# A change to a kernel

A Trainium2 kernel in Tile for eight cores. Each change is traced through the code before it is run; then its result is given, and at the end why.

## The inputs

From the reference program:

~~~python
kernel_name = 'mk_seq_preln_d1_jaxref_r8_22c363'
~~~

The reference program's inputs, by name, type and shape, before any split over the cores:

~~~text
L0_attn_tokens: bfloat16 [32, 256, 128]
L0_attn_norm_w: bfloat16 [128]
L0_attn_Wq: bfloat16 [128, 1024]
L0_attn_Wkv: bfloat16 [128, 2048]
L0_attn_Wo: bfloat16 [1024, 128]
L0_attn_q_gamma: bfloat16 [16, 64]
L0_attn_k_gamma: bfloat16 [16, 64]
L0_ffn_w1: bfloat16 [512, 128]
L0_ffn_b1: bfloat16 [512]
L0_ffn_w2: bfloat16 [128, 512]
L0_ffn_b2: bfloat16 [128]
~~~

## The kernel

This version passes the check below. Parts that the changes do not touch are left out, as marked.

~~~python
from contextlib import ExitStack
from concourse import mybir
import concourse.bass as bass
from concourse.masks import make_identity
AF = mybir.ActivationFunctionType
ALU = mybir.AluOpType
AX = mybir.AxisListType
BF = mybir.dt.bfloat16
F16 = mybir.dt.float16
F32 = mybir.dt.float32
I32 = mybir.dt.int32
NB = 4
H = 16
SCL = 64.0 / 50.0
CAP = 50.0 / 8.0
EPS_LN = 1e-5
# ... lines 17 to 22 stand in the diff
    def __init__(self, tag, make):
        self.tag, self.make, self.ap, self.left, self.slot = tag, make, None, 0, False
    def __getitem__(self, k):
        return self.ap[k]
class Op:
    pass
class Sched:
    LAT = {"PE": 250.0, "ACT": 180.0, "DVE": 160.0, "POOL": 130.0, "SP": 0.0}
    TURNS = ("raw", "sq", "qk", "v", "R", "tt", "pT", "on", "oT", "hT", "fin", "x2")
    def __init__(self, slots):
        self.ops, self.writer, self.readers = [], {}, {}
        self.slots = dict(slots)
        self.turn = {}
    def buf(self, tag, make):
        b = Buf(tag, make)
        b.ops, b.prev = [], None
        if tag in self.TURNS:
            line = self.turn.setdefault(tag, [])
            if len(line) >= self.slots[tag]:
                b.prev = line[len(line) - self.slots[tag]]
            line.append(b)
        return b
# ... lines 45 to 51 stand in the diff
        deps = list(after)
        for k in r:
            deps.append(self.writer[k])
            self.readers.setdefault(k, []).append(o)
        for k in w:
            if k in self.writer:
                deps.append(self.writer[k])
                deps += [x for x in self.readers.get(k, []) if x is not o]
            self.writer[k] = o
            self.readers[k] = []
        o.deps = [d for d in deps if d is not o]
        o.start = o.end = None
        for b in bufs:
            b.left += 1
            b.ops.append(o)
        self.ops.append(o)
        return o
    def lat(self, d, o):
        return self.LAT[d.eng] * (0.8 if d.eng == o.eng else 1.0)
    def path(self):
# ... lines 72 to 77 left out
        left = {o: 0 for o in self.ops}
# ... lines 79 to 83 left out
        ready = [o for o in self.ops if left[o] == 0]
        n = 0
        while ready:
            o = ready.pop()
            n += 1
            dur = o.dur(3e4) if callable(o.dur) else o.dur
            o.path = dur + max([self.lat(o, s) + s.path for s in out[o]], default=0.0)
            for d in o.after:
                if d in left:
                    left[d] -= 1
                    if left[d] == 0:
                        ready.append(d)
        assert n == len(self.ops), "the ops form a loop"
    def plan(self):
# ... lines 98 to 139 stand in the diff
            free[o.eng] = o.end
            for b in o.bufs:
# ... lines 142 to 149 stand in the diff
    def fill(self, order):
        if self.filler is None:
# ... lines 152 to 163 stand in the diff
            while o.start - last > 250 and last < end:
                t1 = min(o.start, last + 900)
                have = sum(c for t, c in done if t > last - self.TICK)
                span(last + 1, self.DENSE - have, t1)
                last = t1
            done.append((o.start, getattr(o.dur, "cols", 0.0)))
            last = max(last, o.end)
        return sorted(order + more, key=lambda o: o.start)
    filler = None
    def run(self):
# ... lines 174 to 178 left out
def pe(cols, n=1, rows=1.0):
    d = lambda t: cols * 0.53 + 4 * n
    d.cols = cols * rows
    return d
def act_p(n):
    return (n + 61) / 1.2
def act_s(n):
    return (n + 224) / 1.2
def dve(n, rate=1):
    return 66 + n / 0.96 / rate
def pool_tt(n):
    return 160 + 1.87 * n
def kernel(tc, ins, outs):
    nc = tc.nc
# ... lines 193 to 199 stand in the diff
        wk = es.enter_context(tc.tile_pool(name="wk", bufs=2))
        dr = es.enter_context(tc.tile_pool(name="dr", bufs=2, space=bass.MemoryType.DRAM))
# ... lines 202 to 213 stand in the diff
            return cst.tile(shape, dt, name=name)
        x = keep("x", [128, NB, 2, 128])
        wq, wk_raw, wv, wkg, gbc = (keep(n, [128, 1024]) for n in ("wq", "wk_raw", "wv", "wkg", "gbc"))
        gpart = keep("gpart", [128, 2, 8])
        gs = keep("gs", [8, 2, 4, 64])
        gx = keep("gx", [8, 4, 64], F32)
        gz8 = keep("gz8", [8, 4, 64], F32)
        gg = keep("gg", [8, 4, 64])
        nw = keep("nw", [128, 1])
        nwf = keep("nwf", [128, 1], F32)
# ... lines 224 to 230 stand in the diff
        ones1 = keep("ones1", [1, 256])
        wsum0 = keep("wsum0", [128, 2])
        wsum = keep("wsum", [128, 8, 2])
        sel = keep("sel", [8, 4, 8, 64])
        st = keep("st", [128, 8, 6], F32)
        mv = keep("mv", [128, 8, 2], F32)
        xn, xnT = keep("xn", [128, 8, 128]), keep("xnT", [128, 8, 128])
        rs, vv = keep("rs", [128, 8], F32), keep("vv", [128, 8], F32)
        n1 = [keep(f"n1{i}", [128, 8], F32) for i in range(2)]
        n1s = keep("n1s", [128, 8], I32)
        x1 = keep("x1", [128, 8, 128], F32)
        x2T = keep("x2T", [128, 8, 128])
        sg1, sg2, bw1, bw2, w1T, w2T = (keep(n, [128, 4, 128]) for n in ("sg1", "sg2", "bw1", "bw2", "w1T", "w2T"))
        al1, al2 = keep("al1", [128, 4], F32), keep("al2", [128, 1], F32)
        every = keep("every", [128, NB, 8, 256])
        gp, gz, gb = (keep(n, [128, 8], F32) for n in ("gp", "gz", "gb"))
        V, A, P, T, D = nc.vector, nc.scalar, nc.gpsimd, nc.tensor, nc.sync
        wkv_d = ins["L0_attn_Wkv"]
        gq_d, gk_d = ins["L0_attn_q_gamma"], ins["L0_attn_k_gamma"]
        V.memset(gs[:], 0.0)
        D.dma_start(out=x[:, 0], in_=tokens[0].rearrange("(p t) d -> p t d", t=2))
        A.dma_start(out=wq[:, 0:512], in_=ins["L0_attn_Wq"][:, 0:512])
        D.dma_start(out=wk_raw[:, 0:512], in_=wkv_d[:, 0:512])
        P.dma_start(out=nw[:], in_=ins["L0_attn_norm_w"][:].rearrange("(p f) -> p f", f=1))
        for j, d in enumerate((gq_d, gk_d)):
            D.dma_start(out=gs[4:8, j], in_=d[:, :].rearrange("(f h) d -> h f d", f=4))
        make_identity(nc, ident[:])
        D.dma_start(out=wv[:], in_=wkv_d[:, 1024:2048])
        D.dma_start(out=wq[:, 512:1024], in_=ins["L0_attn_Wq"][:, 512:1024])
        D.dma_start(out=wk_raw[:, 512:1024], in_=wkv_d[:, 512:1024])
# ... lines 261 to 267 stand in the diff
        D.dma_start(out=wo[:], in_=ins["L0_attn_Wo"][:, :].rearrange("(c p) d -> p c d", p=128))
        def arrive(key, t):
            o = S.op("SP", 0.0, lambda: None, w=[key])
            o.start, o.end = t, t
            S.ops.remove(o)
# ... lines 273 to 282 stand in the diff
        V.memset(wsum0[:], 0.0)
        V.memset(wsum0[0:64, 0:1], 1.0)
        V.memset(wsum0[64:128, 1:2], 1.0)
        V.memset(wsum[:], 0.0)
        arrive("ident", 1500)
        S.op("DVE", 100, lambda: V.tensor_copy(nwf[:], nw[:]), r=["nw"], w=["nwf"])
        def newton_pool(y, xx, cur, t, iters=2):
            for k in range(iters):
                dst = y if k == iters - 1 else cur
                P.tensor_tensor(t, xx, cur, op=ALU.mult)
                P.tensor_tensor(t, t, cur, op=ALU.mult)
# ... lines 294 to 298 left out
        def newton_dve(y, xx, s, cur, t, iters=2):
            seed_dve(xx, s, cur)
            for k in range(iters):
                dst = y if k == iters - 1 else cur
                V.scalar_tensor_tensor(t, xx, -0.5, cur, op0=ALU.mult, op1=ALU.mult)
                V.tensor_tensor(t, t, cur, op=ALU.mult)
                V.scalar_tensor_tensor(dst, t, 1.5, cur, op0=ALU.add, op1=ALU.mult)
        def norm1(t0, n, fast):
            k = f"n{t0}"
            xk = "x0" if t0 == 0 else "x13"
            sl = slice(t0, t0 + n)
            def f1():
                for t in range(t0, t0 + n):
# ... lines 312 to 318 stand in the diff
                S.op("DVE", 80, lambda: V.reciprocal(rs[:, sl], vv[:, sl]), r=[k + "vv"], w=[k + "rs"])
            else:
                def f2():
                    V.tensor_scalar(vv[:, sl], mv[:, sl, 1], 1.0 + EPS_RMS, EPS_RMS * EPS_LN, op0=ALU.mult, op1=ALU.add)
                    seed_dve(vv[:, sl], n1s[:, sl], n1[0][:, sl])
# ... lines 324 to 330 stand in the diff
                S.op("DVE" if fast else "POOL", 450 if fast else 1000, f3, r=[k + "rs", k + "mv"], w=[f"xn{t}"])
                def f4(t=t, pt=pt):
# ... lines 333 to 339 stand in the diff
            if b not in B:
                B[b] = dict(raw=sb("raw", [128, 8, 2, 256], BF), sq=sb("sq", [128, 8, 2, 256], BF), qk=sb("qk", [128, 8, 2, 256], BF),
                            v=sb("v", [128, 2, H, 65], BF), oT=sb("oT", [128, 2, 8, 128], BF))
            return B[b]
        def tt_op(eng, n, dst, a, b_, **kw):
            e = V if eng == "DVE" else P
            S.op(eng, dve(n, 2) if eng == "DVE" else pool_tt(n), lambda: e.tensor_tensor(dst(), a(), b_(), op=ALU.mult), **kw)
        def evac(eng, n, dst, pt, **kw):
            if eng == "DVE":
                S.op("DVE", dve(n), lambda: V.tensor_copy(dst(), pt[:]), **kw)
            else:
                S.op("ACT", act_p(n), lambda: A.copy(dst(), pt[:]), **kw)
        def proj(b, c, eng, square):
            pb = per_batch(b)
            pt = mm([128, 2, 256])
            wks = wk_raw if b == 0 else wkg
            wkeys = ["w0" if c < 4 else "w1h"] + (["wkg"] if b else [])
            def f():
                for j, w in enumerate((wq, wks)):
                    T.matmul(pt[:, j], w[:, 128 * c:128 * c + 128], flat(xnT[:, 2 * b:2 * b + 2], "p a b -> p (a b)"), start=True, stop=True)
            S.op("PE", pe(512, 2), f, r=[f"xnT{b}"] + wkeys, w=[("pp", b, c)], bufs=[pt, pb["raw"]] + ([pb["sq"]] if square == "ACT" else []))
            raw = lambda: pb["raw"][:, c]
            evac(eng, 512, raw, pt, r=[("pp", b, c)], w=[("raw", b, c)], bufs=[pt, pb["raw"]])
            if square == "ACT":
                S.op("ACT", act_p(512), lambda: A.square(pb["sq"][:, c], pt[:]), r=[("pp", b, c)], w=[("sq", b, c)], bufs=[pt, pb["sq"]])
            else:
                tt_op(square, 512, lambda: pb["sq"][:, c], raw, raw, r=[("raw", b, c)], w=[("sq", b, c)], bufs=[pb["raw"], pb["sq"]])
        def proj_pair(q, eng, squares):
            pb = per_batch(0)
            pt = big([128, 2, 2, 256])
            def f():
                for i in range(2):
                    for j, w in enumerate((wq, wk_raw)):
                        T.matmul(pt[:, i, j], w[:, 256 * q + 128 * i:256 * q + 128 * i + 128], flat(xnT[:, 0:2], "p a b -> p (a b)"), start=True, stop=True)
            keys = [(0, 2 * q), (0, 2 * q + 1)]
            S.op("PE", pe(1024, 4), f, r=["xnT0", "w0" if q < 2 else "w1h"], w=[("pp", 0, q)], bufs=[pt, pb["raw"], pb["sq"]])
            two = slice(2 * q, 2 * q + 2)
            evac(eng, 1024, lambda: pb["raw"][:, two], pt, r=[("pp", 0, q)], w=[("raw",) + k for k in keys], bufs=[pt, pb["raw"]])
            if squares == "ACT":
                S.op("ACT", act_p(1024), lambda: A.square(pb["sq"][:, two], pt[:]), r=[("pp", 0, q)], w=[("sq",) + k for k in keys], bufs=[pt, pb["sq"]])
            else:
                for (b, c), e in zip(keys, squares):
                    raw = lambda c=c: pb["raw"][:, c]
# ... lines 383 to 407 stand in the diff
                    newton_dve(rb[:], sv[:], si[:], sd[:], r[:])
            S.op("DVE", {"ACT": 1, "POOL": 3, "DVE": 9}[how] * (dve(m) + 60), f0, r=[("ss",) + key], w=[("sv",) + key], bufs=[ss])
            last = ("sv",) + key
            if how == "ACT":
                S.op("ACT", act_s(m) - 50, lambda: A.sqrt(sd[:], sv[:]), r=[last], w=[("sd",) + key])
                def f2():
                    with nc.allow_low_precision(reason="bf16 scale"):
                        V.reciprocal(rb[:], sd[:])
                S.op("DVE", 30 + 7.3 * m, f2, r=[("sd",) + key], w=[("rb",) + key])
                last = ("rb",) + key
            elif how == "POOL":
                S.op("POOL", 2 * (3 * pool_tt(m) + 160 + m), lambda: newton_pool(rb[:], sv[:], sd[:], r[:]), r=[last], w=[("rb",) + key])
# ... lines 420 to 428 stand in the diff
            for c in range(n):
                pt = mm([128, 2, 256])
                def f(c=c, pt=pt):
                    for j in range(2):
                        o = 2 * n * j + 2 * c
                        T.matmul(pt[:, j], flat(sel[:, c0 // 2, o:o + 2, :], "p a b -> p (a b)"), rT[:], start=True, stop=True)
                S.op("PE", pe(512, 2), f, r=[("rT", b, c0), f"sel{c0 // 2}"], w=[("bc", b, c0 + c)], bufs=[pt, pb["qk"]])
                S.op("DVE", dve(512), lambda c=c, pt=pt: V.tensor_tensor(pb["qk"][:, c0 + c], pb["raw"][:, c0 + c], pt[:], op=ALU.mult),
                     r=[("bc", b, c0 + c), ("raw", b, c0 + c)], w=[("qk", b, c0 + c)], bufs=[pt, pb["raw"], pb["qk"]])
        def bcast_dma(b, c0, n, rT):
            pb = per_batch(b)
            rd = S.buf("rdram", lambda: dr.tile([32, 256], BF, name="rdram", tag="rdram"))
            R = sb("R", [128, 2, n, 256], BF)
            def f():
                D.dma_start(out=rd[0:4 * n], in_=rT[:])
                for h2 in range(2):
                    src = rd[0:4 * n].rearrange("(c h) t -> h c t", h=2)[h2].unsqueeze(0).to_broadcast([64, 2 * n, 256])
                    (D if h2 == 0 else D).dma_start(out=flat(R[64 * h2:64 * h2 + 64], "p q c t -> p (q c) t"), in_=src)
            S.op("SP", 5000 + 300 * n, f, r=[("rT", b, c0)], w=[("R", b, c0)], bufs=[rd, R])
            for c in range(c0, c0 + n):
                pb["R", c] = (R, c0)
        def scale_sbuf(b, c, eng):
            pb = per_batch(b)
            R, c0 = pb["R", c]
            tt_op(eng, 512, lambda: pb["qk"][:, c], lambda: pb["raw"][:, c], lambda: R[:, :, c - c0],
                  r=[("R", b, c0), ("raw", b, c)], w=[("qk", b, c)], bufs=[pb["raw"], pb["qk"], R])
        def v_tile(b, t, gg_, eng):
            pb = per_batch(b)
            pt = mm([128, 8, 64])
            if (t, gg_) == (0, 0):
                S.op("POOL", 160, lambda: P.memset(pb["v"][:, :, :, 64:65], 1.0), w=[("v1", b)], bufs=[pb["v"]])
            S.op("PE", pe(512), at=9500.0 if b == 0 else 0.0, fn=lambda: T.matmul(flat(pt[:], "p a b -> p (a b)"), xnT[:, 2 * b + t], wv[:, 512 * gg_:512 * gg_ + 512], start=True, stop=True),
                 r=[f"xnT{b}", "wv"], w=[("vp", b, t, gg_)], bufs=[pt, pb["v"]])
            evac(eng, 512, lambda: pb["v"][:, t, 8 * gg_:8 * gg_ + 8, 0:64], pt, r=[("vp", b, t, gg_)], w=[("v", b, t, gg_)], bufs=[pt, pb["v"]])
        chain, schain = [], []
# ... lines 464 to 466 left out
        def unit(b, g):
# ... lines 468 to 471 left out
            for k in range(4):
                c = 4 * g + k
                sp = big([128, 2, 2, 256])
# ... lines 475 to 484 left out
        def values(b, g, it):
            pb = per_batch(b)
            pT = pb["pT", g]
            op = S.buf("op", lambda: opt)
            rd = keep(f"rd{b}{g}{it}", [128, 2, 4], F32)
            on = sb("on", [128, 2, 4, 64], BF)
            tp = mm([128, 4, 128], BF)
            key = (b, g, it)
            def f1():
                for k in range(8):
                    dst = op[:, k // 4, 65 * (k % 4):65 * (k % 4) + 65]
                    for jt in range(2):
                        T.matmul(dst, pT[:, k // 2, k % 2, jt, 128 * it:128 * it + 128], pb["v"][:, jt, 8 * g + k, :], start=(jt == 0), stop=(jt == 1))
            S.op("PE", pe(16 * 70), f1, r=[("pT", b, g), ("v1", b), ("v", b, 0, g), ("v", b, 1, g)], w=[("o",) + key], bufs=[op, pT, pb["v"]])
            o4 = lambda: op[:, :, 0:260].rearrange("p a (h d) -> p a h d", h=4)
            S.op("DVE", 120, lambda: V.reciprocal(rd[:], o4()[:, :, :, 64]), r=[("o",) + key], w=[("rd",) + key], bufs=[op])
            S.op("DVE", dve(512), lambda: V.tensor_tensor(on[:], o4()[:, :, :, 0:64], rd[:].unsqueeze(3).to_broadcast([128, 2, 4, 64]), op=ALU.mult),
                 r=[("rd",) + key], w=[("on",) + key], bufs=[op, on])
            def f2():
                onf = flat(on[:], "p a h d -> p (a h d)")
                for k in range(4):
                    T.transpose(tp[:, k], onf[:, 128 * k:128 * k + 128], ident[:])
            S.op("PE", pe(512), f2, r=[("on",) + key], w=[("tp",) + key], bufs=[on, tp, pb["oT"]])
            S.op("DVE", dve(512, 2), lambda: V.tensor_copy(pb["oT"][:, it, 4 * g:4 * g + 4], tp[:]), r=[("tp",) + key], w=[("oT",) + key], bufs=[tp, pb["oT"]])
        def attn_out(b, eng):
            pb = per_batch(b)
            m2, ve, na, nb_, r2 = (keep(f"{k}{b}", [128, 4], F32) for k in ("m2", "ve", "na", "nb", "r2"))
            s6 = keep(f"s6{b}", [128, 12], F32)
            ni = keep(f"ni{b}", [128, 2], I32)
            x1b = x1[:, 2 * b:2 * b + 2]
            ap = mm([128, 2, 128])
            for it in range(2):
                def f1(it=it):
                    for c in range(8):
                        T.matmul(ap[:, it], pb["oT"][:, it, c], wo[:, c], start=(c == 0), stop=(c == 7))
                S.op("PE", pe(1024), f1, r=[("oT", b, 0, it), ("oT", b, 1, it), "wo"], w=[("ap", b, it)], bufs=[pb["oT"], ap])
            def f2():
                V.tensor_tensor(x1b, ap[:], x[:, b], op=ALU.add)
                for it in range(2):
                    V.bn_stats(s6[:, 6 * it:6 * it + 6], x1[:, 2 * b + it])
                for it in range(2):
                    V.bn_aggr(m2[:, 2 * it:2 * it + 2], s6[:, 6 * it:6 * it + 6])
                V.tensor_scalar(ve[:, 0:2], m2[:, 1:4:2], EPS_LN, None, op0=ALU.add)
                if eng == "POOL":
                    seed_dve(ve[:, 0:2], ni[:], na[:, 0:2])
                else:
                    newton_dve(r2[:, 0:2], ve[:, 0:2], ni[:], na[:, 0:2], nb_[:, 0:2])
            S.op("DVE", 1600 if eng == "POOL" else 2700, f2, r=[("ap", b, 0), ("ap", b, 1)], w=[("r2", b)], bufs=[ap])
# ... lines 533 to 561 stand in the diff
                D.dma_start(out=gbc[:], in_=gd[:].rearrange("f h d -> (f h d)").unsqueeze(0).to_broadcast([128, 1024]))
            S.op("SP", 5500, f4, r=["gg"], w=["gbc"])
            S.op("DVE", dve(1024, 2), lambda: V.tensor_tensor(wkg[:], wk_raw[:], gbc[:], op=ALU.mult), r=["gbc", "w0", "w1h"], w=["wkg"])
            def f5():
                P.tensor_scalar(gpart[:], gpart[:], 1.0, None, op0=ALU.add)
                P.tensor_tensor(gp[:], gpart[:, 0], gpart[:, 1], op=ALU.mult)
                P.tensor_scalar(gz[:], gp[:], 0.0, GMIN, op0=ALU.is_equal, op1=ALU.mult)
                P.tensor_tensor(gb[:], gp[:], gz[:], op=ALU.add)
                P.tensor_tensor(gp[:], gb[:], gb[:], op=ALU.mult)
            S.op("POOL", 1100, f5, r=["gpart"], w=["gp"])
            def f6():
# ... lines 573 to 583 stand in the diff
                    P.tensor_tensor(bw[:], sg[:], sc, op=ALU.mult)
                S.op("POOL", 1300, f, r=[f"al{i}", f"sg{i}"], w=[f"bw{i}"])
                pt = mm([128, 4, 128], BF)
                def f2(bw=bw, pt=pt):
                    for k in range(4):
                        T.transpose(pt[:, k], bw[:, k], ident[:])
                S.op("PE", pe(512), f2, r=[f"bw{i}"], w=[f"bwp{i}"], bufs=[pt])
                S.op("DVE", dve(512, 2), lambda wT=wT, pt=pt: V.tensor_copy(wT[:], pt[:]), r=[f"bwp{i}"], w=[f"wT{i}"], bufs=[pt])
        def ffn(b, after):
            hT = sb("hT", [128, 4, 256], BF)
# ... lines 594 to 603 stand in the diff
                for k in range(2):
                    T.matmul(pt[:, k], ones1[:, 0:128], b2[:], start=True, stop=False)
                    for c in range(4):
                        T.matmul(pt[:, k], hT[:, c, 128 * k:128 * k + 128], w2T[:, c], start=False, stop=(c == 3))
            S.op("PE", pe(1280), f, r=[("hT", b), "wT1", "b12"], w=[("y", b)], bufs=[hT, pt])
            S.op("DVE", 333, lambda: V.tensor_tensor(fin[:], pt[:], x1[:, 2 * b:2 * b + 2], op=ALU.add), r=[("y", b)], w=[("fin", b)], bufs=[fin, pt])
            def f():
                with tc.collective(replica_groups=[list(range(8))], shared_outs=[every[:, b]], sems=1) as cc:
                    (recv,) = cc.sems
                    cc.remote_dma_broadcast_einops(every[:, b], flat(fin[:], "p a b -> p (a b)"), remote_sem=recv, repeat="R p f -> S p R f")
                    cc.wait_inc(recv, 16, acquire=[every[:, b]])
                D.dma_start(out=out.rearrange("(r b) (p t) d -> b p r (t d)", r=8, t=2)[b], in_=every[:, b])
# ... lines 616 to 643 stand in the diff
                    values(b, g, it)
            attn_out(b, "POOL" if b < NB - 1 else "DVE")
        for b in range(NB):
            ffn(b, [last])
        with tc.manual_schedule():
            S.run()
~~~

## The check

Each version is built for the chip and then run in the instruction-level simulator with its race detector on. The run must end, and the outputs must be finite and agree with the reference within bounds. A version can fail by a data race, a semaphore race, a deadlock, NaN or inf, wrong values, a read of memory that it has not written, or a refusal by the build. The simulator fills memory that was never written with NaN and refuses most reads of bytes that still belong to an earlier tile. Tile gives a tile its slot at its first write; tiles of one tag take their slots in the order in which the code first writes them, while other ready work may be reordered; a deadlock over slots is found when the kernel is built. The race detector takes semaphore waits and drains, with what follows from them, as order. Queue order serves between TensorE's matmuls and transposes, except in the row-tile case below; on another engine it does not order a compute instruction's write after an earlier compute instruction's read, whatever the distance. It also counts as data races, when nothing orders them, two engines on one PSUM bank and 32-partition quadrant, reads included; two matmuls from different row tiles of one tiling mode into one bank and quadrant; and two Pool instructions in which different Q7 cores both read or both write the same 16 partitions, the cores being counted from each operand's start partition. A wait on an engine's compute instruction covers its earlier compute instructions. Most reads of SBUF or PSUM bytes last written under another tensor's name are refused, padding included.

## Change 1, to the kernel above

~~~diff
--- before.py
+++ after.py
@@ -17,6 +17,15 @@
 EPS_RMS = 1.1920929e-07
 GMIN = 2.0 ** -20
 MAGIC = float(0x5F3759DF)
+DEFAULT = {
+    "raw0": lambda q: "DVE" if q < 2 else "ACT",
+    "sq": lambda b, c: "DVE" if c % 4 == 3 or (b == 0 and c % 2) else "POOL",
+    "norm": lambda b, c: "POOL" if b != 1 else "DVE",
+    "raw": lambda b, c: "ACT" if c % 4 == 3 else "DVE",
+    "scale": lambda b, c: "POOL" if c in (3, 6) else "DVE",
+    "v": lambda b, t, g: "ACT" if b == 0 and g == 0 else "DVE",
+}
+PLACE = {}
 def input_shard_spec():
     return {"L0_attn_tokens": (("core_a", "core_b", "hbm"), None, None)}
 class Buf:
@@ -45,7 +54,7 @@
     def op(self, eng, dur, fn, bias=0.0, r=(), w=(), bufs=(), after=(), at=0.0):
         o = Op()
         o.at = at
-        if eng in ("DVE", "ACT") and any(b.tag in ("mm", "op") for b in bufs):
+        if eng in ("DVE", "ACT") and any(b.tag in ("mm", "op", "ss", "rp") for b in bufs):
             bias += 1e5
         o.eng, o.dur, o.fn, o.bias, o.bufs = eng, dur, fn, bias, bufs
         o.name = w[0] if w else "?"
@@ -98,42 +107,44 @@
         self.path()
         free = {e: 0.0 for e in self.LAT}
         avail = {t: [0.0] * n for t, n in self.slots.items()}
-        todo = list(self.ops)
+        left, users = {}, {}
+        for o in self.ops:
+            o.prio = o.path + o.bias
+            pend = [d for d in o.after if d.end is None]
+            left[o] = len(pend)
+            for d in pend:
+                users.setdefault(d, []).append(o)
+            o.ready = max([o.at] + [d.end + self.lat(d, o) for d in o.after if d.end is not None])
+        ready = [o for o in self.ops if not left[o]]
         order = []
-        while todo:
+        while ready:
             best = {}
-            for o in todo:
-                t, ok = max(free[o.eng], o.at), True
-                for d in o.after:
-                    if d.end is None:
-                        ok = False
-                        break
-                    t = max(t, d.end + self.lat(d, o))
-                if not ok:
-                    continue
+            for o in ready:
+                t, ok = max(free[o.eng], o.ready), True
                 need = {}
                 for b in o.bufs:
                     if not b.slot:
                         need[b.tag] = need.get(b.tag, 0) + 1
                 for tag, n in need.items():
-                    a = sorted(avail[tag])
+                    a = avail[tag]
                     if len(a) < n:
                         ok = False
                         break
-                    t = max(t, a[n - 1])
+                    t = max(t, sorted(a)[n - 1])
                 if not ok:
                     continue
                 c = best.get(o.eng)
-                now = free[o.eng] + 60
-                if c is None or max(t, now) < max(c[0], now) or (max(t, now) == max(c[0], now) and o.path + o.bias > c[1].path + c[1].bias):
+                t = max(t, free[o.eng] + 60)
+                if c is None or t < c[0] or (t == c[0] and o.prio > c[1].prio):
                     best[o.eng] = (t, o)
             assert best, "no op can run"
-            t, o = min(best.values(), key=lambda c: (c[0], -c[1].path))
+            t, o = min(best.values(), key=lambda c: (c[0], -c[1].prio))
+            t = max(free[o.eng], o.ready)
             for b in o.bufs:
                 if not b.slot:
                     a = avail[b.tag]
                     a.sort()
-                    a.pop(0)
+                    t = max(t, a.pop(0))
                     b.slot = True
             dur = o.dur(t) if callable(o.dur) else o.dur
             o.start, o.end = t, t + dur
@@ -142,8 +153,14 @@
                 b.left -= 1
                 if b.left == 0:
                     avail[b.tag].append(o.end + self.LAT[o.eng])
-            todo.remove(o)
+            ready.remove(o)
+            for u in users.get(o, ()):
+                left[u] -= 1
+                u.ready = max(u.ready, o.end + self.lat(o, u))
+                if not left[u]:
+                    ready.append(u)
             order.append(o)
+        assert len(order) == len(self.ops), "no op can run"
         order.sort(key=lambda o: o.start)
         return self.fill(order)
     TICK, DENSE = 3413.0, 3500.0
@@ -152,12 +169,12 @@
             return order
         done, more, last = [], [], 300.0
         def span(t, cols, t1):
-            n = int(min((t1 - t - 60) / (0.53 * 252), cols / 252))
+            n = int(min((t1 - t - 60) / (0.53 * 188), cols / 188))
             if n > 0:
                 o = Op()
-                o.eng, o.start, o.end, o.bufs, o.name = "PE", t, t + n * 0.53 * 252, [], "fill"
+                o.eng, o.start, o.end, o.bufs, o.name = "PE", t, t + n * 0.53 * 188, [], "fill"
                 o.fn = lambda: [self.filler() for _ in range(n)]
-                done.append((t, n * 252.0))
+                done.append((t, n * 188.0))
                 more.append(o)
         end = max(o.end for o in order if o.eng == "ACT")
         for o in [o for o in order if o.eng == "PE"]:
@@ -193,7 +210,7 @@
     tokens = ins["L0_attn_tokens"]
     out = outs[0]
     bufs_of = {"raw": 2, "sq": 2, "qk": 2, "v": 2, "R": 2, "tt": 2, "pT": 2, "on": 2, "oT": 2,
-               "sp": 2, "op": 1, "mm": 2, "rdram": 2, "hT": 2, "fin": 4, "x2": 2}
+               "sp": 2, "op": 1, "mm": 2, "ss": 1, "rp": 1, "rdram": 2, "hT": 2, "fin": 4, "x2": 2}
     S = Sched(bufs_of)
     with ExitStack() as es:
         cst = es.enter_context(tc.tile_pool(name="cst", bufs=1))
@@ -202,12 +219,17 @@
         ps_s = es.enter_context(tc.tile_pool(name="ps_s", bufs=2, space=bass.MemoryType.PSUM))
         ps_o = es.enter_context(tc.tile_pool(name="ps_o", bufs=1, space=bass.MemoryType.PSUM))
         ps_m = es.enter_context(tc.tile_pool(name="ps_m", bufs=2, space=bass.MemoryType.PSUM))
+        opt = ps_o.tile([128, 2, 512], F32, name="opt")
         def sb(tag, shape, dt):
             return S.buf(tag, lambda: wk.tile(shape, dt, name=tag, tag=tag, bufs=bufs_of[tag]))
         def mm(shape, dt=F32):
             return S.buf("mm", lambda: ps_m.tile(shape, dt, name="mm", tag="mm"))
         def big(shape):
             return S.buf("sp", lambda: ps_s.tile(shape, F32, name="sp", tag="sp"))
+        def sums(n):
+            return S.buf("ss", lambda: opt[:, 0, 260:260 + n])
+        def turned(p):
+            return S.buf("rp", lambda: opt[0:p, 1, 260:388].bitcast(BF))
         def flat(ap, s):
             return ap.rearrange(s)
         def keep(name, shape, dt=BF):
@@ -224,7 +246,8 @@
         wo = keep("wo", [128, 8, 128])
         w1 = keep("w1", [128, 4, 128])
         w2 = keep("w2", [128, 4, 128])
-        b1, b2 = keep("b1", [1, 512]), keep("b2", [1, 128])
+        b1, b2 = keep("b1", [4, 128]), keep("b2", [1, 128])
+        blk = keep("blk", [4, 4, 256])
         ident = keep("ident", [128, 128])
         ncap = keep("ncap", [128, 1], F32)
         erms = keep("erms", [128, 1], F32)
@@ -261,7 +284,7 @@
         D.dma_start(out=w1[:], in_=ins["L0_ffn_w1"][:, :].rearrange("(c p) d -> p c d", p=128))
         D.dma_start(out=w2[:], in_=ins["L0_ffn_w2"][:, :].rearrange("p (c d) -> p c d", c=4))
         D.dma_start(out=x[:, 1:NB], in_=tokens[1:NB].rearrange("b (p t) d -> p b t d", t=2))
-        D.dma_start(out=b1[:], in_=ins["L0_ffn_b1"][:].rearrange("(f p) -> f p", f=1))
+        D.dma_start(out=b1[:], in_=ins["L0_ffn_b1"][:].rearrange("(f p) -> f p", f=4))
         D.dma_start(out=b2[:], in_=ins["L0_ffn_b2"][:].rearrange("(f p) -> f p", f=1))
         for j, d in enumerate((gq_d, gk_d)):
             D.dma_start(out=gpart[:, j], in_=d[:, :].rearrange("(c two) d -> (two d) c", two=2))
@@ -273,10 +296,11 @@
         for key, t in (("x0", 2300), ("w0", 2900), ("nw", 3000), ("gs", 4000), ("wv", 4600), ("w1h", 5600), ("w12", 6500), ("x13", 7000),
                        ("b12", 8000), ("gpart", 9000), ("wo", 10000)):
             arrive(key, t)
-        opt = ps_o.tile([128, 2, 512], F32, name="opt")
+        P.memset(blk[:], 1.0)
+        P.affine_select(out=blk[:], in_=blk[:], pattern=[[-1, 4], [0, 256]], compare_op=ALU.is_equal, fill=0.0, base=0, channel_multiplier=1)
         zeros = keep("zeros", [128, 256])
         V.memset(zeros[:], 0.0)
-        S.filler = lambda: T.matmul(opt[:, 0, 260:512], zeros[:, 0:128], zeros[:, 0:252], start=True, stop=True)
+        S.filler = lambda: T.matmul(opt[:, 0, 324:512], zeros[:, 0:128], zeros[:, 0:188], start=True, stop=True)
         V.memset(ncap[:], -CAP)
         V.memset(erms[:], EPS_RMS * EPS_LN)
         V.memset(ones1[:], 1.0)
@@ -312,7 +336,7 @@
                     V.bn_stats(st[:, t, :], x[:, t // 2, t % 2, :])
                 for t in range(t0, t0 + n):
                     V.bn_aggr(mv[:, t, :], st[:, t, :])
-            S.op("DVE", n * 280 + 130, f1, r=[xk], w=[k + "mv"], at=0.0 if t0 == 0 else 9500.0 + 1500.0 * (t0 - 2))
+            S.op("DVE", n * 280 + 130, f1, r=[xk], w=[k + "mv"], at=(0.0, 9500.0, 26000.0, 40000.0)[t0 // 2])
             if fast:
                 S.op("ACT", 190, lambda: A.activation(vv[:, sl], mv[:, sl, 1], AF.Sqrt, scale=1.0 + EPS_RMS, bias=erms[:, 0:1]),
                      r=[k + "mv"], w=[k + "vv"])
@@ -324,7 +348,7 @@
                 S.op("DVE", 480, f2, r=[k + "mv"], w=[k + "vv"])
                 S.op("POOL", 1900, lambda: newton_pool(rs[:, sl], vv[:, sl], n1[0][:, sl], n1[1][:, sl]), r=[k + "vv"], w=[k + "rs"])
             for t in range(t0, t0 + n, 2):
-                pt = mm([128, 256], BF)
+                pt = turned(128)
                 def f3(t=t):
                     for q in range(t, t + 2):
                         (V if fast else P).tensor_scalar(xn[:, q], x[:, q // 2, q % 2, :], mv[:, q, 0:1], rs[:, q:q + 1], op0=ALU.subtract, op1=ALU.mult)
@@ -333,7 +357,7 @@
                     for q in range(2):
                         T.transpose(pt[:, 128 * q:128 * q + 128], xn[:, t + q], ident[:])
                 S.op("PE", pe(256), f4, r=[f"xn{t}", "ident"], w=[f"xp{t}"], bufs=[pt])
-                S.op("DVE", 260, lambda t=t, pt=pt: V.tensor_scalar(flat(xnT[:, t:t + 2], "p a b -> p (a b)"), pt[:], nwf[:, 0:1], None, op0=ALU.mult),
+                S.op("DVE", 260, lambda t=t, pt=pt: V.tensor_scalar(flat(xnT[:, t:t + 2], "p a b -> p (a b)"), pt.ap, nwf[:, 0:1], None, op0=ALU.mult),
                      r=[f"xp{t}", "nwf"], w=[f"xnT{t // 2}"], bufs=[pt])
         B = {}
         def per_batch(b):
@@ -383,25 +407,24 @@
                     tt_op(e, 512, lambda c=c: pb["sq"][:, c], raw, raw, r=[("raw", b, c)], w=[("sq", b, c)], bufs=[pb["raw"], pb["sq"]])
         def head_norm(b, c0, n, how):
             pb = per_batch(b)
-            ss = mm([128, 2, 2, n, 2])
             m = 8 * n
+            ss = sums(m)
             nm = f"{b}{c0}"
             sv, sd, r = (keep(k + nm, [128, m], F32) for k in ("sv", "sd", "r"))
             si = keep("si" + nm, [128, m], I32)
             rb = keep("rb" + nm, [128, m])
             rT = keep("rT" + nm, [4 * n, 256])
-            rp = mm([4 * n, 2, 128], BF)
+            rp = turned(4 * n)
             key = (b, c0)
             def f1():
                 for t in range(2):
                     for c in range(n):
                         for j in range(2):
                             ws = wsum[:, c0 + c] if (j and b) else wsum0[:]
-                            T.matmul(ss[:, t, j, c], pb["sq"][:, c0 + c, j, 128 * t:128 * t + 128], ws, start=True, stop=True)
+                            T.matmul(ss[:, 2 * ((2 * t + j) * n + c):2 * ((2 * t + j) * n + c) + 2], pb["sq"][:, c0 + c, j, 128 * t:128 * t + 128], ws, start=True, stop=True)
             S.op("PE", 4 * n * 30, f1, r=[("sq", b, c0 + c) for c in range(n)] + (["wsum"] if b else []), w=[("ss",) + key], bufs=[ss, pb["sq"]])
-            ssf = lambda: flat(ss[:], "p t j c h -> p (t j c h)")
             def f0():
-                V.tensor_scalar(sv[:], ssf(), 1e-24, None, op0=ALU.max)
+                V.tensor_scalar(sv[:], ss.ap, 1e-24, None, op0=ALU.max)
                 if how == "POOL":
                     seed_dve(sv[:], si[:], sd[:])
                 elif how == "DVE":
@@ -420,9 +443,9 @@
                 last = ("rb",) + key
             def f3():
                 for t in range(2):
-                    T.transpose(rp[:, t], rb[:, 4 * n * t:4 * n * t + 4 * n], ident[:])
+                    T.transpose(rp[:, 128 * t:128 * t + 128], rb[:, 4 * n * t:4 * n * t + 4 * n], ident[:])
             S.op("PE", pe(256), f3, r=[last], w=[("rp",) + key], bufs=[rp])
-            S.op("DVE", 200, lambda: V.tensor_copy(rT[:], flat(rp[:], "p a b -> p (a b)")), r=[("rp",) + key], w=[("rT",) + key], bufs=[rp])
+            S.op("DVE", 200, lambda: V.tensor_copy(rT[:], rp.ap), r=[("rp",) + key], w=[("rT",) + key], bufs=[rp])
             return rT
         def scale_psum(b, c0, n, rT):
             pb = per_batch(b)
@@ -533,29 +556,29 @@
             if eng == "POOL":
                 S.op("POOL", 1900, lambda: newton_pool(r2[:, 0:2], ve[:, 0:2], na[:, 0:2], nb_[:, 0:2]), r=[("r2", b)], w=[("r2", b)])
             x2 = sb("x2", [128, 2, 128], BF)
-            tp = mm([128, 2, 128], BF)
+            tp = turned(128)
             def f4():
                 for it in range(2):
                     (V if eng == "DVE" else P).tensor_scalar(x2[:, it], x1[:, 2 * b + it], m2[:, 2 * it:2 * it + 1], r2[:, it:it + 1], op0=ALU.subtract, op1=ALU.mult)
             S.op(eng, 460 if eng == "DVE" else 1000, f4, r=[("r2", b)], w=[("x2", b)], bufs=[x2])
             def f5():
                 for it in range(2):
-                    T.transpose(tp[:, it], x2[:, it], ident[:])
+                    T.transpose(tp[:, 128 * it:128 * it + 128], x2[:, it], ident[:])
             S.op("PE", pe(256), f5, r=[("x2", b)], w=[("x2p", b)], bufs=[x2, tp])
-            S.op("DVE", 200, lambda: V.tensor_copy(x2T[:, 2 * b:2 * b + 2], tp[:]), r=[("x2p", b)], w=[("x2T", b)], bufs=[tp])
+            S.op("DVE", 200, lambda: V.tensor_copy(flat(x2T[:, 2 * b:2 * b + 2], "p a b -> p (a b)"), tp.ap), r=[("x2p", b)], w=[("x2T", b)], bufs=[tp])
         def gammas():
             def f2():
-                V.tensor_scalar(gs[:, 1], gs[:, 1], 1.0, None, op0=ALU.add)
-                V.scalar_tensor_tensor(gx[:], gs[:, 0], 1.0, gs[:, 1], op0=ALU.add, op1=ALU.mult)
-            S.op("DVE", 350, f2, r=["gs"], w=["gx"])
+                P.tensor_scalar(gs[:], gs[:], 1.0, None, op0=ALU.add)
+                P.tensor_tensor(gx[:], gs[:, 0], gs[:, 1], op=ALU.mult)
+            S.op("POOL", 1100, f2, r=["gs"], w=["gx"])
             for q in range(4):
                 S.op("POOL", 680, lambda q=q: P.affine_select(
                     out=sel[:, q], in_=gx[:, q].unsqueeze(1).to_broadcast([8, 8, 64]), pattern=[[-1, 8], [0, 64]],
                     compare_op=ALU.is_equal, fill=0.0, base=0, channel_multiplier=1), r=["gx"], w=[f"sel{q}"])
             def f3():
-                V.tensor_scalar(gz8[:], gx[:], 0.0, GMIN, op0=ALU.is_equal, op1=ALU.mult)
-                V.tensor_tensor(gg[:], gx[:], gz8[:], op=ALU.add)
-            S.op("DVE", 500, f3, r=["gx"], w=["gg"])
+                P.tensor_scalar(gz8[:], gx[:], 0.0, GMIN, op0=ALU.is_equal, op1=ALU.mult)
+                P.tensor_tensor(gg[:], gx[:], gz8[:], op=ALU.add)
+            S.op("POOL", 1050, f3, r=["gx"], w=["gg"])
             gd = dr.tile([4, 4, 64], BF, name="gd", tag="gd", bufs=1)
             def f4():
                 D.dma_start(out=gd[:].rearrange("f h d -> h f d"), in_=gg[4:8])
@@ -573,11 +596,11 @@
                 V.reciprocal(gp[:], gp[:])
                 V.tensor_copy(wsum[0:64, :, 0], gp[0:64])
                 V.tensor_copy(wsum[64:128, :, 1], gp[64:128])
-            S.op("DVE", 420, f6, r=["gp"], w=["wsum"])
+            S.op("DVE", 320, f6, r=["gp"], w=["wsum"])
         def ffn_weights():
             for i, (w, sg, al, bw, wT, n) in enumerate(((w1, sg1, al1, bw1, w1T, 128.0), (w2, sg2, al2, bw2, w2T, 512.0))):
                 S.op("ACT", 613, lambda sg=sg, w=w: A.sign(sg[:], w[:]), 65000.0, r=["w12"], w=[f"sg{i}"])
-                S.op("DVE", 700, lambda al=al, w=w, i=i: V.tensor_reduce(al[:], w[:], op=ALU.add, axis=AX.X if i == 0 else AX.XY, apply_absolute_value=True), at=25000.0 + 4000.0 * i, r=["w12"], w=[f"al{i}"])
+                S.op("DVE", 700, lambda al=al, w=w, i=i: V.tensor_reduce(al[:], w[:], op=ALU.add, axis=AX.X if i == 0 else AX.XY, apply_absolute_value=True), at=70000.0, r=["w12"], w=[f"al{i}"])
                 def f(sg=sg, al=al, bw=bw, n=n, i=i):
                     P.tensor_scalar(al[:], al[:], 1.0 / n, None, op0=ALU.mult)
                     sc = al[:].unsqueeze(2).to_broadcast([128, 4, 128])
@@ -594,10 +617,11 @@
             fin = sb("fin", [128, 2, 128], BF)
             hp = big([128, 4, 256])
             def f0():
-                for c in range(4):
-                    T.matmul(hp[:, c], b1[:, 128 * c:128 * c + 128], ones1[:], start=True, stop=False)
-                    T.matmul(hp[:, c], w1T[:, c], flat(x2T[:, 2 * b:2 * b + 2], "p a b -> p (a b)"), start=False, stop=True)
-            S.op("PE", pe(2048), f0, r=[("x2T", b), "wT0", "b12"], w=[("h", b)], bufs=[hp], after=after)
+                for c in range(0, 4, 2):
+                    T.matmul(hp[:, c:c + 2], b1[:], blk[:, c:c + 2], start=True, stop=False)
+                    for i in range(c, c + 2):
+                        T.matmul(hp[:, i], w1T[:, i], flat(x2T[:, 2 * b:2 * b + 2], "p a b -> p (a b)"), start=False, stop=i == c + 1)
+            S.op("PE", pe(2048), f0, r=[("x2T", b), "wT0", "b12"], w=[("h", b)], bufs=[hp], after=schain[-1:])
             S.op("ACT", act_p(1024), lambda: A.activation(flat(hT[:], "p a b -> p (a b)"), flat(hp[:], "p a b -> p (a b)"), AF.Gelu), r=[("h", b)], w=[("hT", b)], bufs=[hp, hT], after=after)
             pt = mm([128, 2, 128])
             def f():
@@ -616,28 +640,27 @@
             S.op("POOL", 3000, f, r=[("fin", b)], w=[("sent", b)], bufs=[fin])
         norm1(0, 2, True)
         gammas()
+        def who(*key):
+            return PLACE.get(key) or DEFAULT[key[0]](*key[1:])
         for q in range(4):
-            proj_pair(q, "DVE" if q < 2 else "ACT", "ACT" if q < 2 else ("POOL", "DVE"))
+            proj_pair(q, who("raw0", q), "ACT" if q < 2 else (who("sq", 0, 2 * q), who("sq", 0, 2 * q + 1)))
         for q in range(4):
-            scale_psum(0, 2 * q, 2, head_norm(0, 2 * q, 2, "ACT" if q < 2 else "DVE"))
+            scale_psum(0, 2 * q, 2, head_norm(0, 2 * q, 2, "ACT" if q < 2 else who("norm", 0, q)))
         for b in range(1, NB):
             norm1(2 * b, 2, False)
         ffn_weights()
-        for g in range(2):
-            for t in range(2):
-                v_tile(0, t, g, "DVE")
         for b in range(NB):
             if b:
                 n = 4 if b == 1 else 8
                 for c in range(8):
-                    proj(b, c, "ACT" if c in (3, 7) else "DVE", "DVE" if c == 7 else "POOL")
+                    proj(b, c, who("raw", b, c), who("sq", b, c))
                 for c0 in range(0, 8, n):
-                    bcast_dma(b, c0, n, head_norm(b, c0, n, "DVE" if b == 1 else "POOL"))
+                    bcast_dma(b, c0, n, head_norm(b, c0, n, who("norm", b, c0)))
                 for c in range(8):
-                    scale_sbuf(b, c, "POOL" if c in (3, 6) else "DVE")
+                    scale_sbuf(b, c, who("scale", b, c))
+            for g in range(2):
                 for t in range(2):
-                    for g in range(2):
-                        v_tile(b, t, g, "DVE")
+                    v_tile(b, t, g, who("v", b, t, g))
             for g in range(2):
                 last = unit(b, g)
                 for it in range(2):
~~~

### Trace

1. The main hunks in order:
   - DEFAULT and PLACE tables are added.
   - The bias test in `op` gains "ss" and "rp".
   - `plan` is rewritten around a ready list.
   - The filler accounting goes from 252 to 188 columns.
   - Slots "ss":1 and "rp":1 are added.
   - `opt` is created earlier, and `sums` and `turned` return views of it.
   - `b1` becomes [4,128] and `blk` [4,4,256] is new. The b1 load uses f=4, and blk is built by memset and `affine_select`.
   - The filler writes `opt[:, 0, 324:512]`.
   - norm1, head_norm and attn_out move their small PSUM tiles from "mm" into `opt`.
   - gammas moves from DVE to Pool.
   - The durations and times of f6 and al change.
   - The ffn bias matmuls are merged, and `after=schain[-1:]` is set.
   - Engine placement goes through `who`, and v_tile moves and is reordered.

2. PSUM space. `ps_s` holds two tiles of 4 KiB (4 banks), `opt` is 2×2 KiB (2 banks) and `ps_m` holds two of 1 bank. That makes 8 banks, unchanged. The largest mm tile left is `[128, 2, 256]` F32, exactly 2 KiB.

3. Columns of `opt`. Attention output takes `op[:, :, 0:260]` in both banks. `sums(n)` takes bank 0 from 260 to 260+m, where m = 8n. For n = 2, 4, 8 the ends are 276, 292 and 324. The filler starts at 324 and 512−324 = 188, which matches `zeros[:, 0:188]`. `turned` takes bank 1 columns 260:388, that is 128 words or 256 bf16. No two uses share bytes except successive users of one slot. "ss" and "rp" have one slot each, and the slot frees only after the reader is placed.

4. The ss index. The old layout was (t, j, c, h), with flat index 2·((2t+j)n+c)+h. The new column start is `2 * ((2 * t + j) * n + c)` and two columns are written. For n=2: the first trip (0,0,0) writes 0:2, a middle trip (1,0,1) writes 10:12, and the last (1,1,1) writes 14:16. All 16 columns are written before `ss.ap` is read. For n=8 the last write is 62:64. The later slice `rb[:, 4*n*t:4*n*t+4*n]` still selects one t.

5. Does sharing a bank break an accumulation? The Trainium skill's PSUM page says a `first_mm` matmul clears written bits over the whole 2 KiB bank in its quadrants, and that a bf16 transpose clears the bank's bits too. The exposed group is in values.f1: `start=(jt == 0), stop=(jt == 1)`, two consecutive matmuls. Every ss matmul is a group of its own. A filler or transpose is a separate Op, and `o.fn()` emits an op's matmuls together, so nothing falls between jt=0 and jt=1. Data of finished groups survive a clear of bits. This closes.

6. Does a bank collision appear? DVE reads ss or op in bank 0 while PE may start a filler, and DVE reads rp in bank 1 while PE may start values.f1. Both are now far more frequent pairs. They lie in one tensor, `opt`, and the dependency tracker serializes any same-bank pair of two engines within one tensor. The semaphores therefore exist even with disjoint columns. The cost is time, not correctness.

7. The transposed view. `opt[0:p, 1, 260:388].bitcast(BF)` gives [p, 256]. p is 128 for norm1 and attn_out, and 4n = 8, 16, 32 for head_norm. Transposing `rb` [128,4n] gives [4n,128], placed at 0:128 and 128:256. Each output starts on a 4-byte boundary with even length, so the paired-word rule for bf16 transposes is met. `rT` is [4n,256], equal to `rp.ap`. The reads `pt.ap` and `tp.ap` sit inside lambdas, so they are evaluated at run time. The lines of `run` that set `.ap` are left out, but `__getitem__` already uses `self.ap` at the same moment. Reader and writer use the same view of the same tensor.

8. FFN bias. b1 row k holds b1[128k:128k+128]. `affine_select` with pattern `[[-1, 4], [0, 256]]` and channel_multiplier 1 keeps cells with p−i = 0, so blk[k,i,:] is 1 only for k=i. For c=0: K=4, N=512, output `hp[:, 0:2]`, exactly bank 0, `start=True`. Then i=0 and i=1 add with `start=False`, onto bits just set, with stop True only at i=1. For c=2 the same happens in the second bank. The result is b1[128i+m] + w1T·x2T. The second matmul clears nothing. `last_mm` has no effect on hardware by the PSUM page, so column 0 lacking its own stop does not alter data. K=4 and K=128 both start at row 0, so there are no different row tiles of one mode.

9. Writers of blk and b1. Both are traced before `S.run()`, so the reading matmul follows them in program order and gets waits. memset and select on Pool cover partitions 0:4, one Q7 core.

10. gammas on Pool. `gs` was zeroed on all 8 rows and rows 4:8 are loaded. `P.tensor_scalar(gs[:], gs[:], 1.0...)` makes rows 0:4 ones, and `gx` there is 1, as before. Does rounding 1+gq to bf16 matter? f5 adds 1 to `gpart`, using the same bf16 values, so gx and gp agree more closely than before. The change is at most about 2^-8 relative. All operands are SBUF starting at partition 0, so the Pool core split is consistent. `is_equal`/`mult` on Pool is the form f5 has.

11. Placement. `who("norm",0,q)` for q=2,3 gives POOL, where the old value was DVE. f0 seeds `sd`, then `newton_pool(rb, sv, sd, r)` runs, with `last` still `("sv")`, and f3 reads `("rb")`. The "POOL" branch line is printed and sets w=("rb"). Whether `last` is updated after it falls in the lines left out, which the diff shows as context: `last = ("rb",) + key`. v_tile for b=0, g=0 goes to ACT via `A.copy`, legal from PSUM to SBUF. (t,g)=(0,0) is still the first trip, so the ones column is written by the memset and read through `("v1", b)`.

12. The new plan. Any duplicates in `o.after` would be counted twice in `left` and entered twice in `users`, so they would cancel. Slot times are taken with `t = max(t, a.pop(0))`, and slots return only when `b.left == 0`. An op's start is therefore not before its dependencies' end nor before the release of its slot. Sorting by start keeps a valid order. The index `(0.0, 9500.0, 26000.0, 40000.0)[t0 // 2]` takes t0 = 0, 2, 4, 6, so 0 to 3.

13. Could ffn hold both "sp" slots too early? f0 now waits on `schain[-1:]` and gelu on `last`. The filling of schain is left out; as named it is a chain within `unit`. If hp(2) and hp(3) went first, gelu(2) would wait on hT(0) and lock. The longer path of f0(0), which gelu(2) follows through the hT turn, puts b=0 and b=1 ahead when they tie. x2T(0) is also ready earliest. A planner dead end is not shown by any printed line.

14. Weighing. The riskiest new access is the shared use of `opt` by DVE reads, fillers, ss matmuls and transposes. The same-tensor bank tracking of step 6 and the disjoint columns of step 3 close it. Residual doubt lies in the hidden schain lines and the bitcast view. The forecast is a pass.

Verdict before the run: it passes the check (chance of passing: 83 in 100).

### Result

The version deadlocked.

~~~text
concourse.bass_interp.DeadlockException: Deadlock detected!
Tile r20_255 (needed by I-1108, InstTensorTensor from kernel.py::316) is waiting for a slot of tag 'r20' (without tag= or offset=, a tile's tag is its name) of pool 'cst' (bufs=1); all of that tag's slots are held by r20_227.
If the tiles on a line above must be live at the same time, raise bufs= for their tag or give some of them another tag.
Core 0, ins I-1109, InstTensorTensor from kernel.py::317 deadlocked waiting for instruction I-1108, InstTensorTensor from kernel.py::316 to complete in instruction I-1109
Core 0, ins I-1110, InstTensorScalarPtr from kernel.py::318 deadlocked waiting for instruction I-1109, InstTensorTensor from kernel.py::317 to complete in instruction I-1110
Core 0, ins I-1111, InstTensorTensor from kernel.py::319 deadlocked waiting for instruction I-1109, InstTensorTensor from kernel.py::317 to complete in instruction I-1111
Core 0, ins I-1111, InstTensorTensor from kernel.py::319 deadlocked waiting for instruction I-1110, InstTensorScalarPtr from kernel.py::318 to complete in instruction I-1111
Core 0, ins I-1111, InstTensorTensor from kernel.py::319 deadlocked waiting for instruction I-1108, InstTensorTensor from kernel.py::316 to complete in instruction I-1111
Core 0, ins I-1112, InstTensorTensor from kernel.py::316 deadlocked waiting for instruction I-1111, InstTensorTensor from kernel.py::319 to complete in instruction I-1112
Core 0, ins I-1112, InstTensorTensor from kernel.py::316 deadlocked waiting for instruction I-1110, InstTensorScalarPtr from kernel.py::318 to complete in instruction I-1112
Core 0, ins I-1113, InstTensorTensor from kernel.py::317 deadlocked waiting for instruction I-1111, InstTensorTensor from kernel.py::319 to complete in instruction I-1113
Core 0, ins I-1113, InstTensorTensor from kernel.py::317 deadlocked waiting for instruction I-1112, InstTensorTensor from kernel.py::316 to complete in instruction I-1113
[cut]
~~~

## Trying a fix

The message says that `r20_255` waits for the single slot of tag `r20` in `cst`, held by `r20_227`. Two printed places build that name: `attn_out(0)` with `keep(f"{k}{b}", ...)` from "r2" and 0, and `head_norm(2, 0, ...)` with `keep(k + nm, ...)` from "r" and "20". The waiting I-1108 fits `head_norm`, where `newton_pool` writes `r` first. The holder is then `r2` of `attn_out(0)`, whose last reader is `f4`. The clash is older than the change. The rewritten `plan`, with the new `at` times and placements, likely sets the `head_norm` Newton step between the first write of `r2` and `f4`, so the slot cannot come free in time. The log is cut. The two values need separate slots in any order, so a distinct name in `attn_out` serves, while reordering would leave the clash. No other printed pair of `keep` names coincides.

~~~diff
--- before.py
+++ after.py
@@ -532,5 +532,5 @@
         def attn_out(b, eng):
             pb = per_batch(b)
-            m2, ve, na, nb_, r2 = (keep(f"{k}{b}", [128, 4], F32) for k in ("m2", "ve", "na", "nb", "r2"))
+            m2, ve, na, nb_, r2 = (keep(f"{k}{b}", [128, 4], F32) for k in ("m2", "ve", "na", "nb", "rstd"))
             s6 = keep(f"s6{b}", [128, 12], F32)
             ni = keep(f"ni{b}", [128, 2], I32)
~~~

The tags become `rstd0` to `rstd3`, and `r20` belongs to `head_norm(2, 0)` alone, so its Newton step waits for no other tile. The old shared slot had the size of the `[128, 16 * 4]` tile, so the split adds only one `[128, 4]` F32 tile, 16 bytes a partition before padding. The remaining risk is a second fault hidden by this one, such as the hidden `schain` lines or the shared `opt` views. It weighs little against the exact match of names. Chance of passing: 86 in 100.

The patched version passed the check.

The try's "The two values need separate slots in any order" is too strong: one slot serves where the schedule keeps the two lives apart, as it did before the change. The run confirms that separate names for the two tiles end the deadlock; it does not show the planned order, which the try guessed at with "likely", and the patched version was not run on a chip. The patch cures the fault: every part of the change stays, no order is added, and its price is one small tile more in `cst`. The printed `keep` names show no second place to mend.

## Why change 1 failed

A tile made without a tag or `offset=` takes its name as its tag, so in a one-slot pool two tiles of one name take turns on one slot, and the second's first write waits for the first's last use. The rule comes from the message. Before the change both names and the "POOL" norm of batch 2 were already there; only the planned order, which is not printed, kept the two lives apart. The wait never ends where the last reader of `r2`, the `f4` of `attn_out(0)` on Pool, stands behind the waiting Newton step on Pool; that placement is inferred, since the new order is not printed either.

On a chip. The build stops while the instructions are being ordered, so no program exists and nothing reaches a chip.

The trace in hindsight. No step listed the names passed to `keep`. Step 12 came nearest: "Sorting by start keeps a valid order" holds only for the dependencies and slots that `Sched` knows, and `keep` tiles are not in `bufs`. Expanding the printed f-strings shows what it missed: the suffixes of head_norm give r00, r02, r04, r06, r10, r14, r20, r30, and attn_out gives r20 to r23. One name meets, and nothing in a rewritten `plan` orders its two lives. The exact order needs the planner to be run; the hazard does not.

Step 13 looked for a slot lock only among the planner's tags ("sp", hT) and settled its order by an unworked tie of path lengths. "A planner dead end is not shown by any printed line" concerns the planner's own slots and leaves Tile's slots untested. Step 14 carried both gaps into its pass. The PSUM column counts in steps 3 and 4 recount correctly.

To carry over. When a change reorders a hand-made schedule, expand every generated tile name and look for a tag with more tiles than slots, which in a one-slot pool means two tiles of one name. A planner that does not track those tiles can place a later tile's first write before the last read of the tile whose slot it needs.
